# A change to a kernel

A Trainium2 kernel in Tile for eight cores. Each change is traced through the code before it is run; then its result is given, and at the end why.

## The inputs

From the reference program:

~~~python
kernel_name = 'mk_adaln_d1_jaxref_r4_3edea1'
~~~

The reference program's inputs, by name, type and shape, before any split over the cores:

~~~text
L0_attn_x: bfloat16 [8, 1024, 256]
L0_attn_Wq: bfloat16 [256, 256]
L0_attn_bq: bfloat16 [256]
L0_attn_Wk: bfloat16 [256, 256]
L0_attn_bk: bfloat16 [256]
L0_attn_Wv: bfloat16 [256, 256]
L0_attn_bv: bfloat16 [256]
L0_attn_Wp: bfloat16 [256, 256]
L0_attn_bp: bfloat16 [256]
L0_ffn_wqkv: bfloat16 [2, 256, 1536]
L0_ffn_q_scale: bfloat16 [2, 64]
L0_ffn_k_scale: bfloat16 [2, 64]
L0_ffn_wo: bfloat16 [2, 512, 256]
L0_ffn_ln_g: bfloat16 [2, 256]
L0_ffn_ln_b: bfloat16 [2, 256]
L0_ffn_w1: bfloat16 [2, 256, 1364]
L0_ffn_b1: bfloat16 [2, 1364]
L0_ffn_w2: bfloat16 [2, 682, 256]
L0_ffn_b2: bfloat16 [2, 256]
L0_c: bfloat16 [8, 256]
L0_wmod: bfloat16 [256, 1536]
~~~

## The kernel

This version passes the check below.

~~~python
import numpy as np
import ml_dtypes
import concourse.bass as bass
from concourse import mybir
from concourse.masks import make_identity
F32 = mybir.dt.float32
BF = mybir.dt.bfloat16
AF = mybir.ActivationFunctionType
OP = mybir.AluOpType
AX = mybir.AxisListType
NOSYNC = mybir.DependencyInfo(mybir.DependencyClass.NoSync, mybir.DependencyReason.DATA)
T, C, NT, NCH = 1024, 256, 8, 4
H, D = 16, 16
LH, LD = 8, 64
HID = 682
def input_shard_spec():
    ax = ("core_a", "core_b", "hbm")
    return {"L0_attn_x": (ax, None, None), "L0_c": (ax, None)}
class Eng:
    def __init__(self, eng, cost, name, per, fix):
        self.eng, self.cost, self.name, self.per, self.fix = eng, cost, name, per, fix
    def __getattr__(self, op):
        f = getattr(self.eng, op)
        def call(*a, **k):
            o = k.get("out", a[0] if a else None)
            n = 1
            for d in o.shape[1:]:
                n *= d
            if op == "tensor_reduce":
                n = 4 * n + 700
            self.cost[self.name] = self.cost.get(self.name, 0.0) + self.fix + self.per * n
            return f(*a, **k)
        return call
def _rope_tables():
    half = np.arange(0, LD, 2, dtype=np.float64)
    inv = 1.0 / 10000.0 ** (half / LD)
    t = np.arange(T, dtype=np.float64)
    fr = np.concatenate([t[:, None] * inv[None]] * 2, axis=-1)
    base = (half + 0.4 * LD) / (1.4 * LD)
    sc = base[None, :] ** ((t - T // 2) / 64.0)[:, None]
    sc = np.concatenate([sc, sc], axis=-1)
    sg = np.concatenate([-np.ones(LD // 2), np.ones(LD // 2)])[None]
    cos, sin = np.cos(fr), np.sin(fr) * sg
    tab = np.stack([cos * sc * 8.0, cos / sc, sin * sc * 8.0, sin / sc], axis=1)
    tab = tab.reshape(NT, 128, 4, LD).transpose(1, 0, 2, 3)
    return np.ascontiguousarray(tab).astype(ml_dtypes.bfloat16)
def kernel(tc, ins, outs):
    nc = tc.nc
    out = outs[0]
    I = {k[3:]: v for k, v in ins.items()}
    cost = {}
    S, SY, NG = nc.scalar, nc.sync, nc.gpsimd
    V = Eng(nc.vector, cost, "V", 0.0007, 0.09)
    G = Eng(nc.gpsimd, cost, "G", 0.0015, 0.14)
    PE = Eng(nc.tensor, cost, "P", 0.00052, 0.016)
    SA = Eng(nc.scalar, cost, "S", 0.00084, 0.07)
    def bc(ap, shape):
        return ap.to_broadcast(shape)
    with (
        tc.tile_pool(name="cst", bufs=1) as cst,
        tc.tile_pool(name="wk", bufs=2) as wk,
        tc.tile_pool(name="pp", bufs=3) as ppool,
        tc.tile_pool(name="dr", bufs=1, space=bass.MemoryType.DRAM) as drp,
        tc.tile_pool(name="ps", bufs=2, space=bass.MemoryType.PSUM) as ps,
    ):
        def ct(shape, dt, name, tag=None):
            return cst.tile(shape, dt, name=name, tag=tag or name)
        banks = {"a_done": False, "unit": None, "n": 0,
                 "of": {(0, 2): "bb", (1, 0): "ba", (1, 1): "ba", (0, 3): "bc", (1, 2): "bb", (1, 3): "bc"}}
        def bank(tag, shape, dt):
            return ps.tile(shape, dt, name=tag, tag=tag, bufs=2)
        def mmps(shape, dt=F32):
            u = banks["unit"]
            return bank(banks["of"].get(u, "ba") if banks["a_done"] else "ba", shape, dt)
        def scps(shape, dt=F32):
            banks["n"] += 1
            return bank("bb" if banks["n"] % 2 else "bc", shape, dt)
        act = {"since": [], "fence": None}
        def ACT(out_, in_, func, **kw):
            m = SA.activation(out_, in_, func, **kw)
            if func == AF.Copy:
                return m
            if act["fence"] is not None:
                tc.add_manual_dep(m.ins, act["fence"].ins.name, NOSYNC, reason="table set")
            act["since"].append(m)
            return m
        def load_exp_set():
            m = S.preload_act_table_set("natural_log_exp_and_others")
            for a in act["since"]:
                tc.add_manual_dep(m.ins, a.ins.name, NOSYNC, reason="table set")
            act["since"], act["fence"] = [], m
        load_exp_set()
        x = ct([128, NT, C], BF, "x")
        xv = I["attn_x"][0].rearrange("(t p) c -> p t c", p=128)
        RC, RQ, RK, RV = 0, 2, 4, 6
        rowa = ct([8, 128], BF, "rowa")
        wmod = [wk.tile([128, 2, 512], BF, name="wmod", tag="qk", bufs=3) for _ in range(3)]
        wmv = I["wmod"].rearrange("(k p) n -> p k n", p=128)
        wa = {}
        def load_wa(n, eng):
            wa[n] = ct([128, 2, C], BF, n)
            eng.dma_start(out=wa[n][:], in_=I["attn_" + n].rearrange("(k p) n -> p k n", p=128))
        def load_x(c):
            SY.dma_start(out=x[:, 2 * c:2 * c + 2, :], in_=xv[:, 2 * c:2 * c + 2, :])
        S.dma_start(out=rowa[0:2, :], in_=I["c"][0].rearrange("(k p) -> k p", p=128))
        load_x(0)
        for r, n in ((RQ, "bq"), (RK, "bk"), (RV, "bv")):
            S.dma_start(out=rowa[r:r + 2, :], in_=I["attn_" + n].rearrange("(k p) -> k p", p=128))
        SY.dma_start(out=wmod[0][:], in_=wmv[:, :, 0:512])
        load_wa("Wk", SY)
        load_wa("Wq", SY)
        load_x(1)
        load_wa("Wv", SY)
        for j in (1, 2):
            SY.dma_start(out=wmod[j][:], in_=wmv[:, :, j * 512:j * 512 + 512])
        load_wa("Wp", SY)
        bprow = ct([128, C], BF, "bprow")
        SY.dma_start(out=bprow[:], in_=I["attn_bp"][:].partition_broadcast(128))
        load_x(2)
        load_x(3)
        qkrow = ct([128, 2, 2, LD], BF, "qkrow")
        SY.dma_start(out=qkrow[:, :, 0, :], in_=I["ffn_q_scale"][:].partition_broadcast(128))
        SY.dma_start(out=qkrow[:, :, 1, :], in_=I["ffn_k_scale"][:].partition_broadcast(128))
        tabd = nc.inline_tensor(_rope_tables(), "rope_tab")
        tabb = ppool.tile([128, NT, 4, LD], BF, name="tabb", tag="P")
        SY.dma_start(out=tabb[:], in_=tabd[:])
        rowb = ct([32, 128], BF, "rowb")
        G.memset(rowb[:], 0.0)
        wqkv, wo, w1, w2 = [], [], [], []
        b2row = ct([128, 2, C], BF, "b2row")
        for l in range(2):
            wqkv.append(ct([128, 2, 1536], BF, f"wqkv{l}"))
            wo.append(ct([128, 4, C], BF, f"wo{l}"))
            w1.append(ct([128, 2, 12, 128], BF, f"w1{l}"))
            w2.append(ct([128, 6, C], BF, f"w2{l}"))
            tf = w1[l][:].rearrange("p k f n -> p k (f n)")
            G.memset(tf[:, :, 682:768], 0.0)
            G.memset(tf[:, :, 1450:1536], 0.0)
            G.memset(w2[l][:, 5, :], 0.0)
        def load_layer(l):
            SY.dma_start(out=wqkv[l][:], in_=I["ffn_wqkv"][l].rearrange("(k p) n -> p k n", p=128))
            SY.dma_start(out=wo[l][:], in_=I["ffn_wo"][l].rearrange("(k p) n -> p k n", p=128))
            tf = w1[l][:].rearrange("p k f n -> p k (f n)")
            w1v = I["ffn_w1"][l].rearrange("(k p) n -> p k n", p=128)
            SY.dma_start(out=tf[:, :, 0:682], in_=w1v[:, :, 0:682])
            SY.dma_start(out=tf[:, :, 768:1450], in_=w1v[:, :, 682:1364])
            SY.dma_start(out=w2[l][:, 0:5, :], in_=I["ffn_w2"][l, 0:640, :].rearrange("(k p) n -> p k n", p=128))
            SY.dma_start(out=w2[l][0:42, 5, :], in_=I["ffn_w2"][l, 640:682, :])
        load_layer(0)
        SY.dma_start(out=rowb[0:4, :], in_=I["ffn_ln_g"][:].rearrange("l (k p) -> (l k) p", p=128))
        SY.dma_start(out=rowb[4:8, :], in_=I["ffn_ln_b"][:].rearrange("l (k p) -> (l k) p", p=128))
        b1 = I["ffn_b1"]
        for l in range(2):
            for q, o in ((0, 0), (1, HID)):
                r = 8 + 12 * l + 6 * q
                SY.dma_start(out=rowb[r:r + 5, :], in_=b1[l, o:o + 640].rearrange("(k p) -> k p", p=128))
                SY.dma_start(out=rowb[r + 5:r + 6, 0:42], in_=b1[l:l + 1, o + 640:o + 682])
        SY.dma_start(out=b2row[:], in_=I["ffn_b2"][:].partition_broadcast(128))
        load_layer(1)
        def RL(l, what):
            return {"lg": 2 * l, "lb": 4 + 2 * l, "a": 8 + 12 * l, "g": 14 + 12 * l}[what]
        ident = ct([128, 128], BF, "ident")
        make_identity(nc, ident[:])
        par = ct([128, 2], F32, "par")
        pcol = ct([128, 8], F32, "pcol")
        G.memset(pcol[:], 1.0)
        G.affine_select(out=pcol[:], in_=pcol[:], pattern=[[-16, 8]], compare_op=OP.is_ge, fill=0.0, base=0, channel_multiplier=1)
        G.affine_select(out=pcol[:], in_=pcol[:], pattern=[[16, 8]], compare_op=OP.is_ge, fill=0.0, base=15, channel_multiplier=-1)
        maskd = ct([128, 128], BF, "maskd")
        G.memset(maskd[:], 0.0)
        G.affine_select(out=maskd[:], in_=maskd[:], pattern=[[1, 128]], compare_op=OP.is_ge, fill=-1e30, base=0, channel_multiplier=-1)
        mhalf = ct([128, 2], F32, "mhalf")
        V.memset(mhalf[:], -0.5)
        lnb = ct([128, 1], F32, "lnb")
        V.memset(lnb[:], float(0.5 * 16 * np.log(2.0)))
        pta = mmps([128, 8], BF)
        PE.transpose(pta[:], rowa[:], ident[0:8, 0:8])
        pca = ct([128, 8], F32, "pca")
        V.tensor_copy(pca[:], pta[:])
        sg = ct([128, 2], F32, "sg")
        ACT(sg[:], pca[:, 0:2], AF.Exp, scale=-1.0)
        V.tensor_scalar(out=sg[:], in0=sg[:], scalar1=1.0, scalar2=None, op0=OP.add)
        V.reciprocal(sg[:], sg[:])
        sf = ct([128, 2], F32, "sf")
        V.tensor_tensor(out=sf[:], in0=sg[:], in1=pca[:, 0:2], op=OP.mult)
        scol = ct([128, 4], BF, "scol")
        V.tensor_copy(scol[:, 0:2], sf[:])
        V.tensor_tensor(out=scol[:, 2:4], in0=sf[:], in1=scol[:, 0:2], op=OP.subtract)
        mc = mmps([128, 4])
        for j in range(2):
            for ft in range(2):
                for k in range(4):
                    PE.matmul(mc[:, 2 * j + ft:2 * j + ft + 1], lhsT=wmod[0][:, k % 2, j * 256 + ft * 128:j * 256 + ft * 128 + 128],
                              rhs=scol[:, k:k + 1], start=(k == 0), stop=(k == 3))
        sac = ct([128, 4], F32, "sac")
        V.tensor_copy(sac[:, 0:2], mc[:, 0:2])
        V.tensor_scalar(out=sac[:, 2:4], in0=mc[:, 2:4], scalar1=1.0, scalar2=None, op0=OP.add)
        V.tensor_reduce(out=par[:], in_=pcol[:].rearrange("p (a b) -> p b a", b=2), axis=AX.X, op=OP.add)
        bqm = ct([128, 2, 2], F32, "bqm")
        for ft in range(2):
            for p_ in range(2):
                V.tensor_tensor(out=bqm[:, ft, p_:p_ + 1], in0=pca[:, RQ + ft:RQ + ft + 1], in1=par[:, p_:p_ + 1], op=OP.mult)
        mrow = ct([128, 4, C], BF, "mrow")
        ga, sb, cb1, gb = (mrow[:, i, :] for i in range(4))
        bpg = ct([128, C], BF, "bpg")
        wpg = wa["Wp"]
        w2g = w2[1]
        pc = ct([128, 32], F32, "pc")
        tabs = [ct([128, NT, 4, LD], BF, f"tab{l}") for l in range(2)]
        def setup_rows():
            srep = wk.tile([128, 4, 128], BF, name="srep", tag="ge")
            V.tensor_copy(srep[:], bc(scol[:].unsqueeze(2), [128, 4, 128]))
            bvrep = wk.tile([128, 2, 128], BF, name="bvrep", tag="ge")
            V.tensor_copy(bvrep[:], bc(pca[:, RV:RV + 2].unsqueeze(2), [128, 2, 128]))
            bpp = mmps([128, C])
            for k in range(2):
                PE.matmul(bpp[:], lhsT=bvrep[:, k, :], rhs=wa["Wp"][:, k, :], start=(k == 0), stop=(k == 1))
            bpf = wk.tile([128, C], F32, name="bpf", tag="x2", bufs=3)
            V.tensor_tensor(out=bpf[:], in0=bpp[:], in1=bprow[:], op=OP.add)
            bpf2 = wk.tile([128, C], BF, name="bpf2", tag="bpf2", bufs=1)
            V.tensor_copy(bpf2[:], bpf[:])
            for hf in range(2):
                mr = mmps([128, 512])
                for k in range(4):
                    PE.matmul(mr[:], lhsT=srep[:, k, :], rhs=wmod[1 + hf][:, k % 2, :], start=(k == 0), stop=(k == 3))
                g0, o0 = (0, 1) if hf == 0 else (1, 0)
                gsl = mr[:, g0 * 256:g0 * 256 + 256]
                osl = mr[:, o0 * 256:o0 * 256 + 256]
                sgn = wk.tile([128, C], F32, name="sgn", tag="x2", bufs=3)
                mag = wk.tile([128, C], F32, name="mag", tag="x2", bufs=3)
                V.tensor_scalar(out=sgn[:], in0=gsl, scalar1=0.0, scalar2=2.0, op0=OP.is_ge, op1=OP.mult)
                V.tensor_scalar(out=sgn[:], in0=sgn[:], scalar1=-1.0, scalar2=None, op0=OP.add)
                V.tensor_tensor(out=mag[:], in0=gsl, in1=sgn[:], op=OP.mult)
                V.scalar_tensor_tensor(out=mrow[:, 0 if hf == 0 else 3, :], in0=mag[:], scalar=0.25, in1=sgn[:], op0=OP.max, op1=OP.mult)
                if hf == 0:
                    V.tensor_copy(mrow[:, 1, :], osl)
                    V.tensor_tensor(out=bpg[:], in0=bpf2[:], in1=ga, op=OP.mult)
                    V.tensor_tensor(out=wpg[:], in0=wa["Wp"][:], in1=bc(ga.unsqueeze(1), [128, 2, C]), op=OP.mult)
                else:
                    V.tensor_scalar(out=mrow[:, 2, :], in0=osl, scalar1=1.0, scalar2=None, op0=OP.add)
        def setup_tab(l):
            tb = tabs[l]
            for qk in range(2):
                s_ = qkrow[:, l, qk, :]
                G.tensor_tensor(out=tb[:, :, qk, :], in0=tabb[:, :, qk, :], in1=bc(s_.unsqueeze(1), [128, NT, LD]), op=OP.mult)
                for hf in range(2):
                    o, r = hf * 32, (1 - hf) * 32
                    G.tensor_tensor(out=tb[:, :, 2 + qk, o:o + 32], in0=tabb[:, :, 2 + qk, o:o + 32],
                                    in1=bc(s_[:, r:r + 32].unsqueeze(1), [128, NT, 32]), op=OP.mult)
        def setup_cols():
            pt = mmps([128, 32], BF)
            PE.transpose(pt[:], rowb[:], ident[0:32, 0:32])
            V.tensor_copy(pc[:], pt[:])
        rall = ct([128, 256], F32, "rall")
        safe = {"on": False}
        def rstd(mv, n, tag):
            r = wk.tile([128, n], F32, name=tag, tag=tag)
            V.tensor_scalar(out=r[:], in0=mv[:, :, 1], scalar1=1e-5, scalar2=None, op0=OP.add)
            G.tensor_tensor(out=r[:], in0=r[:], in1=mhalf[:, 0:n], op=OP.pow)
            return r
        def layernorm(src, dst, tag):
            mv = wk.tile([128, 2, 2], F32, name="mv", tag="mv" + tag)
            for i in range(2):
                st = wk.tile([128, 6], F32, name="st", tag="st" + tag)
                V.bn_stats(out=st[:], in_=src[i])
                V.bn_aggr(out=mv[:, i, :], in_=st[:])
            r = rstd(mv, 2, "rs" + tag)
            for i in range(2):
                V.tensor_scalar(out=dst[i], in0=src[i], scalar1=mv[:, i, 0:1], scalar2=r[:, i:i + 1], op0=OP.subtract, op1=OP.mult)
        def transpose_chunk(srcs, nk):
            p_ = mmps([128, nk, 256], BF)
            for i in range(2):
                for k in range(nk):
                    PE.transpose(p_[:, k, i * 128:(i + 1) * 128], srcs[i][:, k * 128:(k + 1) * 128], ident[:])
            return p_
        kT = ct([128, 2, T], BF, "kT")
        qM = [ct([128, 2, 4, 2, 256], BF, f"qM{b_}") for b_ in range(2)]
        for q_ in qM:
            G.memset(q_[:], 0.0)
        vA = ct([128, NT, H, D + 1], BF, "vA")
        G.memset(vA[:, :, :, D:D + 1], 1.0)
        x1 = x
        xr = x
        hx = ct([128, NT, C], BF, "hx")
        def a_pre(c):
            tk = slice(c * 256, c * 256 + 256)
            xn = wk.tile([128, 2, C], BF, name="xn", tag="xn")
            layernorm([x[:, 2 * c + i, :] for i in range(2)], [xn[:, i, :] for i in range(2)], "a")
            p_ = transpose_chunk([xn[:, i, :] for i in range(2)], 2)
            hT = wk.tile([128, 2, 256], BF, name="hT", tag="hT")
            for k in range(2):
                V.tensor_scalar(out=hT[:, k, :], in0=p_[:, k, :], scalar1=sac[:, 2 + k:3 + k], scalar2=sac[:, k:k + 1], op0=OP.mult, op1=OP.add)
            for w, isq in (("Wk", 0), ("Wq", 1)):
                pq = mmps([128, 2, 256])
                for ft in range(2):
                    for k in range(2):
                        PE.matmul(pq[:, ft, :], lhsT=wa[w][:, k, ft * 128:ft * 128 + 128], rhs=hT[:, k, :], start=(k == 0), stop=(k == 1))
                if isq:
                    qE = wk.tile([128, 2, 2, 256], BF, name="qE", tag="qE", bufs=1)
                for ft in range(2):
                    if isq:
                        for p2 in range(2):
                            V.tensor_scalar(out=qE[:, p2, ft, :], in0=pq[:, ft, :], scalar1=par[:, p2:p2 + 1], scalar2=bqm[:, ft, p2:p2 + 1], op0=OP.mult, op1=OP.add)
                    else:
                        V.tensor_scalar(out=kT[:, ft, tk], in0=pq[:, ft, :], scalar1=pca[:, RK + ft:RK + ft + 1], scalar2=None, op0=OP.add)
            for g in range(4):
                V.tensor_copy(qM[c % 2][32 * g:32 * g + 32, :, g, :, :].rearrange("p f r t -> p r f t"), qE[32 * g:32 * g + 32])
            pv = mmps([128, 2, 256])
            for i in range(2):
                for k in range(2):
                    PE.matmul(pv[:, i, :], lhsT=hT[:, k, i * 128:(i + 1) * 128], rhs=wa["Wv"][:, k, :], start=(k == 0), stop=(k == 1))
            V.tensor_copy(vA[:, 2 * c:2 * c + 2, :, 0:D], pv[:].rearrange("p i (h d) -> p i h d", d=D))
        def bank_mm(state, out_, lhsT, rhs):
            m = PE.matmul(out_, lhsT=lhsT, rhs=rhs, start=(state["first"] is None), stop=True, skip_group_check=True)
            if state["first"] is None:
                state["first"] = m
            else:
                tc.add_manual_dep(m.ins, state["first"].ins.name, NOSYNC, reason="bank start")
        def safe_weights(rows, scale, sel):
            n = len(rows)
            sf_ = ppool.tile([128, 1024], F32, name="sfs", tag="P")
            for b0 in range(0, n, 4):
                nb = min(4, n - b0)
                sp_ = mmps([128, 512])
                for b_ in range(nb):
                    PE.matmul(sp_[:, b_ * 128:b_ * 128 + 128], lhsT=rows[b0 + b_][0], rhs=rows[b0 + b_][1], start=True, stop=True)
                V.tensor_scalar(out=sf_[:, b0 * 128:(b0 + nb) * 128], in0=sp_[:, 0:nb * 128], scalar1=scale, scalar2=None, op0=OP.mult)
            for b_, kw in sel.items():
                G.affine_select(out=sf_[:, b_ * 128:b_ * 128 + 128], in_=sf_[:, b_ * 128:b_ * 128 + 128],
                                compare_op=OP.is_ge, fill=-3e38, base=0, **kw)
            mx = wk.tile([128, 1], F32, name="mxs", tag="mxs")
            V.tensor_reduce(out=mx[:], in_=sf_[:, 0:n * 128], axis=AX.X, op=OP.max)
            V.tensor_scalar(out=mx[:], in0=mx[:], scalar1=-1.0, scalar2=None, op0=OP.mult)
            pq_ = wk.tile([128, 1024], BF, name="pqs", tag="m1", bufs=3)
            ACT(pq_[:, 0:n * 128], sf_[:, 0:n * 128], AF.Exp, bias=mx[:])
            pt_ = mmps([128, 8, 128], BF)
            for b_ in range(n):
                PE.transpose(pt_[:, b_, :], pq_[:, b_ * 128:(b_ + 1) * 128], ident[:])
            pT = wk.tile([128, 8, 128], BF, name="pTs", tag="m2", bufs=2)
            V.tensor_copy(pT[:, 0:n, :], pt_[:, 0:n, :])
            return pT
        CAUSAL = dict(pattern=[[-1, 128]], channel_multiplier=1)
        WINDOW = dict(pattern=[[1, 128]], channel_multiplier=-1)
        def a_attn(c):
            oT = wk.tile([128, 2, 256], BF, name="oTA", tag="oTA")
            def pv_group(acc, st, half, par_, j, P):
                for kk in range(2):
                    kt = 2 * j + kk
                    for i in range(2):
                        if j == c and kk == 1 and i == 0:
                            continue
                        col = 256 if (j == c and kk == 1) else kk * 256 + i * 128
                        for g in range(4):
                            hl = 2 * g + par_
                            bank_mm(st, acc[:, i, hl, :], P[:, g, col:col + 128], vA[:, kt, half * 8 + hl, :])
            def finish_half(acc, half):
                rl = rall[:, (2 * c + half) * 16:(2 * c + half) * 16 + 16].rearrange("p (i h) -> p i h", i=2)
                V.reciprocal(rl, acc[:, :, :, D])
                ob = wk.tile([128, 2, 8, D], BF, name="ob", tag="ob")
                V.tensor_tensor(out=ob[:], in0=acc[:, :, :, 0:D], in1=bc(rl.unsqueeze(3), [128, 2, 8, D]), op=OP.mult)
                p_ = transpose_chunk([ob[:, i].rearrange("p h d -> p (h d)") for i in range(2)], 1)
                V.tensor_copy(oT[:, half, :], p_[:, 0, :])
            pend = None
            for half in range(2):
                acc = ps.tile([128, 2, 8, D + 1], F32, name="pva", tag="pva", bufs=1)
                st = {"first": None}
                if safe["on"]:
                    for i in range(2):
                        t = 2 * c + i
                        for hl in range(8):
                            rows = [(qM[c % 2][:, half, hl // 2, hl % 2, i * 128:i * 128 + 128], kT[:, half, kt * 128:kt * 128 + 128]) for kt in range(t + 1)]
                            pT = safe_weights(rows, 0.25, {t: CAUSAL})
                            for kt in range(t + 1):
                                bank_mm(st, acc[:, i, hl, :], pT[:, kt, :], vA[:, kt, half * 8 + hl, :])
                    finish_half(acc, half)
                    continue
                for j in range(c + 1):
                    for par_ in range(2):
                        w_ = 512 if j < c else 384
                        P = ppool.tile([128, 4, 512], BF, name="P", tag="P")
                        for g in range(4):
                            sc = scps([128, 512])
                            for kk in range(2):
                                kt = 2 * j + kk
                                q0 = 128 if (j == c and kk == 1) else 0
                                PE.matmul(sc[:, kk * 256:kk * 256 + 256 - q0], lhsT=kT[:, half, kt * 128:kt * 128 + 128],
                                          rhs=qM[c % 2][:, half, g, par_, q0:256], start=True, stop=True)
                            ACT(P[:, g, 0:w_], sc[:, 0:w_], AF.Exp, scale=0.25)
                        if j == c:
                            pd = P[:].rearrange("p g (a b) -> p g a b", b=256)[:, :, :, 0:128]
                            G.affine_select(out=pd, in_=pd, pattern=[[0, 4], [0, 2], [1, 128]],
                                            compare_op=OP.is_ge, fill=0.0, base=0, channel_multiplier=-1)
                        if pend is not None:
                            pv_group(*pend[0])
                            if pend[1]:
                                finish_half(*pend[1])
                        pend = ((acc, st, half, par_, j, P), (acc, half) if (j == c and par_ == 1) else None)
                        yield 2.0 if j == c else 2.4
            if pend is not None:
                pv_group(*pend[0])
                finish_half(*pend[1])
            G.tensor_tensor(out=xr[:, 2 * c:2 * c + 2, :], in0=x[:, 2 * c:2 * c + 2, :], in1=bc(bpg[:].unsqueeze(1), [128, 2, C]), op=OP.add)
            py = mmps([128, 2, 256])
            for i in range(2):
                for k in range(2):
                    PE.matmul(py[:, i, :], lhsT=oT[:, k, i * 128:(i + 1) * 128], rhs=wpg[:, k, :], start=(k == 0), stop=(k == 1))
            V.tensor_tensor(out=x1[:, 2 * c:2 * c + 2, :], in0=py[:], in1=xr[:, 2 * c:2 * c + 2, :], op=OP.add)
            yield 0.5
        def b_pre(c):
            layernorm([x1[:, 2 * c + i, :] for i in range(2)], [hx[:, 2 * c + i, :] for i in range(2)], "b")
            hc = hx[:, 2 * c:2 * c + 2, :]
            G.tensor_tensor(out=hc, in0=hc, in1=bc(cb1.unsqueeze(1), [128, 2, C]), op=OP.mult)
            G.tensor_tensor(out=hc, in0=hc, in1=bc(sb.unsqueeze(1), [128, 2, C]), op=OP.add)
        L = [{"out": [], "ch": []} for l in range(2)]
        qTs = [ct([128, 2, 4, 256], BF, f"qT{b_}") for b_ in range(3)]
        for q_ in qTs:
            G.memset(q_[:], 0.0)
        units = [0]
        def l_qkv(l, c, xin):
            d_, tab = L[l], tabs[l]
            p_ = transpose_chunk([xin[:, i, :] for i in range(2)], 2)
            xT = wk.tile([128, 2, 257], BF, name=f"xT{l}{c}", tag="xT", bufs=4)
            qT = qTs[units[0] % 3]
            units[0] += 1
            kT_ = wk.tile([128, 4, 256], BF, name=f"kTL{l}{c}", tag="kTL", bufs=4)
            vL = wk.tile([128, 2, LH, LD + 1], BF, name=f"vL{l}{c}", tag="vL", bufs=4)
            G.memset(vL[:, :, :, LD:LD + 1], 1.0)
            if c == 0:
                V.memset(xT[:, 1, 0:1], 0.0)
            else:
                V.tensor_copy(xT[:, 1, 0:1], d_["xc"][:])
            d_["ch"].append((xT, qT, kT_, vL))
            for k in range(2):
                V.tensor_copy(xT[:, k, k:256 + k], p_[:, k, :])
            d_["xc"] = wk.tile([128, 1], BF, name=f"xc{l}{c}", tag="xc", bufs=8)
            V.tensor_copy(d_["xc"][:], p_[:, 1, 255:256])
            yield ("set", ("xc", l, c))
            yield 1.0
            ss = wk.tile([128, 2, 16], F32, name=f"ss{l}{c}", tag="ss")
            rn = wk.tile([128, 2, 16], F32, name=f"rn{l}{c}", tag="rn")
            qks = []
            for i in range(2):
                t = 2 * c + i
                tk = slice(i * 128, i * 128 + 128)
                qk = wk.tile([128, 16, LD], BF, name=f"qk{l}{c}", tag="qk", bufs=3)
                for j in range(3):
                    pq = mmps([128, 512])
                    for k in range(2):
                        PE.matmul(pq[:], lhsT=xT[:, k, tk], rhs=wqkv[l][:, k, j * 512:j * 512 + 512], start=(k == 0), stop=(k == 1))
                    if j < 2:
                        ACT(qk[:, 8 * j:8 * j + 8, :], pq[:].rearrange("p (h d) -> p h d", d=LD), AF.Copy)
                    else:
                        if banks["a_done"]:
                            ACT(vL[:, i, :, 0:LD], pq[:].rearrange("p (h d) -> p h d", d=LD), AF.Copy)
                        else:
                            V.tensor_copy(vL[:, i, :, 0:LD], pq[:].rearrange("p (h d) -> p h d", d=LD))
                    yield 1.0
                sq = wk.tile([128, 16, LD], BF, name=f"sq{l}{c}", tag="sq", bufs=1)
                G.tensor_tensor(out=sq[:], in0=qk[:], in1=qk[:], op=OP.mult)
                m1 = wk.tile([128, 2, 8, LD], BF, name=f"m1{l}{c}", tag="m1", bufs=3)
                m2 = wk.tile([128, 2, 8, 2, 32], BF, name=f"m2{l}{c}", tag="m2", bufs=2)
                qv = qk[:].rearrange("p (a h) d -> p a h d", a=2)
                V.tensor_tensor(out=m1[:], in0=qv, in1=bc(tab[:, t, 0:2, :].unsqueeze(2), [128, 2, 8, LD]), op=OP.mult)
                for hf in range(2):
                    o, r = hf * 32, (1 - hf) * 32
                    V.tensor_tensor(out=m2[:, :, :, hf, :], in0=qv[:, :, :, r:r + 32],
                                    in1=bc(tab[:, t, 2:4, o:o + 32].unsqueeze(2), [128, 2, 8, 32]), op=OP.mult)
                V.tensor_tensor(out=m1[:], in0=m1[:], in1=m2[:].rearrange("p a h x d -> p a h (x d)"), op=OP.add)
                V.tensor_reduce(out=ss[:, i, :], in_=sq[:], axis=AX.X, op=OP.add)
                qks.append(m1)
                yield 3.0
            V.tensor_scalar(out=ss[:], in0=ss[:], scalar1=1e-24, scalar2=2e14, op0=OP.max, op1=OP.min)
            ACT(ss[:], ss[:], AF.Ln, scale=65536.0)
            ACT(rn[:], ss[:], AF.Exp, scale=-0.5, bias=lnb[:])
            yield 1.5
            for i in range(2):
                tk = slice(i * 128, i * 128 + 128)
                m1 = qks[i]
                (G if i == 0 else V).tensor_tensor(out=m1[:], in0=m1[:], in1=bc(rn[:, i, :].rearrange("p (a h) -> p a h", a=2).unsqueeze(3), [128, 2, 8, LD]), op=OP.mult)
                yield 1.0
                p2 = mmps([128, 8, 128], BF)
                mf = m1[:].rearrange("p a h d -> p (a h d)")
                for j in range(8):
                    PE.transpose(p2[:, j, :], mf[:, j * 128:(j + 1) * 128], ident[:])
                for s_ in range(2):
                    V.tensor_copy(qT[64 * s_:64 * s_ + 64, s_, :, tk], p2[64 * s_:64 * s_ + 64, 0:4, :])
                ACT(kT_[:, :, tk], p2[:, 4:8, :], AF.Copy)
                yield 1.0
            yield ("set", ("kv", l, c))
        def l_attn(l, c, xin):
            d_ = L[l]
            if c:
                yield ("need", ("kv", l, c - 1))
                yield ("need", ("oc", l, c - 1))
            xT, qT = d_["ch"][c][0:2]
            oT = wk.tile([128, 4, 257], BF, name=f"oTL{l}{c}", tag="oTL", bufs=2)
            if c == 0:
                V.memset(oT[:, :, 0:1], 0.0)
            else:
                V.tensor_copy(oT[:, :, 0:1], d_["oc"][:])
            Ph = []
            lo = 128 if c == 0 else 0
            blks = ([] if c == 0 else [(2 * c - 1, 0, 0, 1)]) + [(2 * c, 128, 0, 2), (2 * c + 1, 384, 1, 1)]
            for hg in range(0 if safe["on"] else 2):
                P = wk.tile([128, 4, 512], BF, name=f"PL{l}{c}", tag="PL", bufs=3)
                Ph.append(P)
                for sp in range(2):
                    hp = 2 * hg + sp
                    scs = [mmps([128, 512]) for _ in range(2)]
                    sts = [{"first": None} for _ in range(2)]
                    for s_ in range(2):
                        bank_mm(sts[s_], scs[s_][:].rearrange("p (a b) -> p a b", b=128)[:, 1:4:2, :], ident[:], bc(maskd[:].unsqueeze(1), [128, 2, 128]))
                    for kt, col, q0, nq in blks:
                        for s_ in range(2):
                            bank_mm(sts[s_], scs[s_][:, col:col + nq * 128], d_["ch"][kt // 2][2][:, hp, (kt % 2) * 128:(kt % 2) * 128 + 128],
                                    qT[:, s_, hp, q0 * 128:(q0 + nq) * 128])
                    for s_ in range(2):
                        ACT(P[:, 2 * sp + s_, lo:512], scs[s_][:, lo:512], AF.Exp)
                    yield 1.5
                pm = P[:].rearrange("p h (a b) -> p h a b", b=256)[:, :, (1 if c == 0 else 0):2, 0:128]
                G.affine_select(out=pm, in_=pm, pattern=[[0, 4], [0, 1 if c == 0 else 2], [-1, 128]],
                                compare_op=OP.is_ge, fill=0.0, base=0, channel_multiplier=1)
                yield 0.5
            obs = []
            for i in range(2):
                t = 2 * c + i
                ob = wk.tile([128, LH, LD], BF, name=f"obL{l}{c}", tag="obL")
                for hh in range(2):
                    pt_ = "pva" if banks["a_done"] and (l, c) in ((0, 2), (0, 3), (1, 3)) else "pvl"
                    acc = ps.tile([128, 4, LD + 1], F32, name=f"{pt_}{l}{c}", tag=pt_, bufs=1)
                    st = {"first": None}
                    for h4 in range(4):
                        h = hh * 4 + h4
                        if safe["on"]:
                            kts = [t - 1, t] if t else [t]
                            rows = [(qT[:, h % 2, h // 2, i * 128:i * 128 + 128], d_["ch"][kt // 2][2][:, h // 2, (kt % 2) * 128:(kt % 2) * 128 + 128]) for kt in kts]
                            pT = safe_weights(rows, 1.0, {len(kts) - 1: CAUSAL, **({0: WINDOW} if t else {})})
                            for n_, kt in enumerate(kts):
                                bank_mm(st, acc[:, h4, :], pT[:, n_, :], d_["ch"][kt // 2][3][:, kt % 2, h, :])
                            continue
                        for kk in range(2):
                            kt = t - 1 + kk
                            if kt < 0:
                                continue
                            col = i * 256 + kk * 128
                            bank_mm(st, acc[:, h4, :], Ph[hh][:, h4, col:col + 128], d_["ch"][kt // 2][3][:, kt % 2, h, :])
                    r0 = 128 + 64 * l + 16 * c + 8 * i + 4 * hh
                    rl = rall[:, r0:r0 + 4]
                    V.reciprocal(rl, acc[:, :, LD])
                    V.tensor_tensor(out=ob[:, hh * 4:hh * 4 + 4, :], in0=acc[:, :, 0:LD], in1=bc(rl.unsqueeze(2), [128, 4, LD]), op=OP.mult)
                    yield 1.2
                obs.append(ob[:].rearrange("p h d -> p (h d)"))
            yield ("set", ("pv", l, c))
            if (l, c) == (1, NCH - 1) and not safe["on"]:
                send_flag()
            p_ = transpose_chunk(obs, 4)
            V.tensor_copy(oT[:, :, 1:257], p_[:])
            d_["oc"] = wk.tile([128, 4, 1], BF, name=f"oc{l}{c}", tag="oc", bufs=8)
            V.tensor_copy(d_["oc"][:], p_[:, :, 255:256])
            yield ("set", ("oc", l, c))
            yield 1.5
            x2 = wk.tile([128, 2, 384], BF, name=f"x2{l}{c}", tag="x2", bufs=3)
            for i in range(2):
                py = mmps([128, 384])
                for k in range(4):
                    PE.matmul(py[:, 0:256], lhsT=oT[:, k, 1 + i * 128:129 + i * 128], rhs=wo[l][:, k, :], start=(k == 0), stop=(k == 3))
                PE.matmul(py[:, 256:384], lhsT=xT[:, 1, i * 128:i * 128 + 128], rhs=ident[:], start=True, stop=False)
                for k in range(4):
                    PE.matmul(py[:, 256:384], lhsT=oT[:, k, i * 128:i * 128 + 128], rhs=wo[l][:, k, 128:256], start=False, stop=(k == 3))
                V.tensor_tensor(out=x2[:, i, 0:256], in0=py[:, 0:256], in1=xin[:, i, :], op=OP.add)
                ACT(x2[:, i, 256:384], py[:, 256:384], AF.Copy)
            d_["x2", c] = x2
            yield 2.0
        def l_ffn(l, c):
            d_ = L[l]
            x2 = d_["x2", c]
            hn = wk.tile([128, 2, C], BF, name=f"hn{l}{c}", tag="hn")
            src = [x2[:, i, :].rearrange("p (a b) -> p a b", b=128)[:, 0:3:2, :] for i in range(2)]
            layernorm(src, [hn[:, i, :].rearrange("p (a b) -> p a b", b=128) for i in range(2)], "f")
            x2r_t = wk.tile([128, 2, C], BF, name=f"x2r{l}{c}", tag="x2r")
            x2r = x2r_t[:]
            G.tensor_tensor(out=x2r, in0=x2[:, :, 0:256], in1=bc(b2row[:, l, :].unsqueeze(1), [128, 2, C]), op=OP.add)
            if l == 1:
                G.tensor_tensor(out=x2r, in0=x2r, in1=bc(gb.unsqueeze(1), [128, 2, C]), op=OP.mult)
                G.tensor_tensor(out=x2r, in0=x2r, in1=x1[:, 2 * c:2 * c + 2, :], op=OP.add)
            yield 2.5
            p_ = transpose_chunk([hn[:, i, :] for i in range(2)], 2)
            h2 = wk.tile([128, 2, 256], BF, name=f"h2{l}{c}", tag="h2")
            for k in range(2):
                V.tensor_scalar(out=h2[:, k, :], in0=p_[:, k, :], scalar1=pc[:, RL(l, "lg") + k:RL(l, "lg") + k + 1],
                                scalar2=pc[:, RL(l, "lb") + k:RL(l, "lb") + k + 1], op0=OP.mult, op1=OP.add)
            yield 1.0
            hid = ge = wk.tile([128, 6, 256], BF, name=f"ge{l}{c}", tag="ge", bufs=2)
            last = None
            prev = act["since"]
            fence = act["fence"]
            gs = []
            for f2 in range(3):
                pg = mmps([128, 2, 256])
                for f in range(2):
                    for k in range(2):
                        PE.matmul(pg[:, f, :], lhsT=w1[l][:, k, 6 + 2 * f2 + f, :], rhs=h2[:, k, :], start=(k == 0), stop=(k == 1))
                for f in range(2):
                    gcol = RL(l, "g") + 2 * f2 + f
                    m = SA.activation(ge[:, 2 * f2 + f, :], pg[:, f, :], AF.Gelu, bias=pc[:, gcol:gcol + 1])
                    if not gs:
                        for a in prev + ([fence] if fence else []):
                            tc.add_manual_dep(m.ins, a.ins.name, NOSYNC, reason="table set")
                    else:
                        tc.add_manual_dep(m.ins, gs[0].ins.name, NOSYNC, reason="table set")
                    gs.append(m)
            act["since"] = gs
            load_exp_set()
            cost["S"] += 2.6
            yield 3.0
            for f2 in range(3):
                pa = mmps([128, 2, 256])
                for f in range(2):
                    for k in range(2):
                        PE.matmul(pa[:, f, :], lhsT=w1[l][:, k, 2 * f2 + f, :], rhs=h2[:, k, :], start=(k == 0), stop=(k == 1))
                for f in range(2):
                    acol = RL(l, "a") + 2 * f2 + f
                    V.scalar_tensor_tensor(out=hid[:, 2 * f2 + f, :], in0=pa[:, f, :], scalar=pc[:, acol:acol + 1], in1=ge[:, 2 * f2 + f, :], op0=OP.add, op1=OP.mult)
                yield 0.8
            py = mmps([128, 2, 256])
            ww = w2[0] if l == 0 else w2g
            for i in range(2):
                for k in range(6):
                    PE.matmul(py[:, i, :], lhsT=hid[:, k, i * 128:(i + 1) * 128], rhs=ww[:, k, :], start=(k == 0), stop=(k == 5))
            o_ = hx[:, 2 * c:2 * c + 2, :] if l == 0 else ct([128, 2, C], BF, f"piece{c}")[:]
            V.tensor_tensor(out=o_, in0=py[:], in1=x2r, op=OP.add)
            d_["out"].append(o_)
            yield 3.0
        ev, order = {}, []
        def stream_a():
            a_pre(0)
            setup_rows()
            a_pre(1)
            setup_tab(0)
            setup_cols()
            for c in range(NCH):
                if c == 1:
                    G.tensor_tensor(out=w2g[:], in0=w2[1][:], in1=bc(gb.unsqueeze(1), [128, 6, C]), op=OP.mult)
                    setup_tab(1)
                yield from a_attn(c)
                b_pre(c)
                yield 3.0
                yield ("set", ("x", 0, c))
                if c + 2 < NCH:
                    a_pre(c + 2)
                    yield 0.5
            banks["a_done"] = True
        def stream_l(l, c, piece_done):
            yield ("need", ("x", l, c))
            if c:
                yield ("need", ("xc", l, c - 1))
            xin = hx[:, 2 * c:2 * c + 2, :] if l == 0 else L[0]["out"][c]
            n = len(order)
            order.append((l, c))
            if n >= 3:
                yield ("need", ("pv",) + order[n - 3])
            yield from l_qkv(l, c, xin)
            yield from l_attn(l, c, xin)
            yield from l_ffn(l, c)
            if l == 0:
                yield ("set", ("x", 1, c))
            else:
                piece_done(c)
        units_of = [None] + [(l, c) for c in range(NCH) for l in range(2)]
        def drive(tasks, bonus):
            q = [[0.0, i, g, None] for i, g in enumerate(tasks)]
            free = {}
            while q:
                run = [t for t in q if t[3] is None or t[3] in ev]
                for t in run:
                    if t[3] is not None:
                        t[0], t[3] = max(t[0], ev[t[3]]), None
                t = min(run, key=lambda t: (t[0] - bonus[t[1]], t[1]))
                cost.clear()
                banks["unit"] = units_of[t[1]]
                try:
                    r = next(t[2])
                except StopIteration:
                    q.remove(t)
                    continue
                if isinstance(r, tuple) and r[0] == "need":
                    t[3] = r[1]
                    continue
                end = t[0] + (0.0 if t[1] == 0 else sum(cost.values()) + 0.2 * len(cost))
                for e, c_ in cost.items():
                    free[e] = max(free.get(e, 0.0), t[0]) + c_
                    end = max(end, free[e])
                t[0] = end
                if isinstance(r, tuple):
                    ev[r[1]] = t[0]
        def reset_act():
            act["since"], act["fence"] = [], None
            load_exp_set()
        evs = [drp.tile([8, 128, 2 * C], BF, name=f"every{c}") for c in range(NCH - 1)] + [ct([128, 8, 2 * C], BF, "every")]
        evf = ct([128, 8, 16], BF, "evf")
        badc = ct([1, 1], mybir.dt.int32, "badc")
        def store(c, ev_, sb):
            for r in range(8):
                SY.dma_start(out=out[r].rearrange("(t p) c -> p t c", p=128)[:, 2 * c:2 * c + 2, :],
                             in_=(ev_[:, r, :] if sb else ev_[r]).rearrange("p (t c) -> p t c", c=C))
        with tc.collective(replica_groups=[list(range(8))], shared_outs=[e[:] for e in evs] + [evf[:]], sems=NCH + 1) as cc:
            def send_flag():
                f1 = ct([128, 256], F32, "f1")
                V.tensor_scalar(out=f1[:], in0=rall[:], scalar1=1e-37, scalar2=None, op0=OP.is_ge)
                V.scalar_tensor_tensor(out=f1[:], in0=rall[:], scalar=1e30, in1=f1[:], op0=OP.is_le, op1=OP.mult)
                f2 = ct([128, 1], F32, "f2")
                V.tensor_reduce(out=f2[:], in_=f1[:], axis=AX.X, op=OP.min)
                f3 = ct([128, 16], BF, "f3")
                V.tensor_scalar(out=f3[:], in0=bc(f2[:], [128, 16]), scalar1=-1.0, scalar2=1.0, op0=OP.mult, op1=OP.add)
                inc = cc.remote_dma_broadcast_einops(evf[:], f3[:], remote_sem=cc.sems[NCH], repeat="R p f -> S p R f")
                cc.wait_inc(cc.sems[NCH], inc, acquire=[evf[:]])
                ones = ct([128, 1], BF, "ones")
                G.memset(ones[:], 1.0)
                fp = mmps([1, 128])
                PE.matmul(fp[:], lhsT=ones[:], rhs=evf[:].rearrange("p r f -> p (r f)"), start=True, stop=True)
                bad = ct([1, 1], F32, "bad")
                V.tensor_reduce(out=bad[:], in_=fp[:], axis=AX.X, op=OP.max)
                V.tensor_copy(badc[:], bad[:])
            def piece_done(c):
                inc = cc.remote_dma_broadcast_einops(evs[c][:], L[1]["out"][c].rearrange("p t c -> p (t c)"), remote_sem=cc.sems[c],
                                                     repeat="R p f -> S R p f" if c < NCH - 1 else "R p f -> S p R f")
                cc.wait_inc(cc.sems[c], inc, acquire=[evs[c][:]])
                store(c, evs[c], c == NCH - 1)
            drive([stream_a()] + [stream_l(l, c, piece_done) for c in range(NCH) for l in range(2)],
                  [0.0] + [0.0 for c in range(NCH) for l in range(2)])
        again = nc.values_load(badc[0:1, 0:1], min_val=0, max_val=1024)
        with tc.If(again != 0):
            safe["on"] = True
            banks["a_done"] = False
            reset_act()
            for d_ in L:
                d_["out"], d_["ch"] = [], []
            for c in range(NCH):
                SY.dma_start(out=x[:, 2 * c:2 * c + 2, :], in_=xv[:, 2 * c:2 * c + 2, :])
            for c in range(NCH):
                a_pre(c)
                for _ in a_attn(c):
                    pass
                b_pre(c)
            for l in range(2):
                for c in range(NCH):
                    xin = hx[:, 2 * c:2 * c + 2, :] if l == 0 else L[0]["out"][c]
                    for g in (l_qkv(l, c, xin), l_attn(l, c, xin), l_ffn(l, c)):
                        for _ in g:
                            pass
            evr = [drp.tile([8, 128, 2 * C], BF, name=f"again{c}") for c in range(NCH)]
            with tc.collective(replica_groups=[list(range(8))], shared_outs=[e[:] for e in evr], sems=NCH) as c2:
                for c in range(NCH):
                    inc = c2.remote_dma_broadcast_einops(evr[c][:], L[1]["out"][c].rearrange("p t c -> p (t c)"), remote_sem=c2.sems[c], repeat="R p f -> S R p f")
                    c2.wait_inc(c2.sems[c], inc, acquire=[evr[c][:]])
                    store(c, evr[c], False)
~~~

## The check

Each version is built for the chip and then run in the instruction-level simulator with its race detector on. The run must end, and the outputs must be finite and agree with the reference within bounds. A version can fail by a data race, a semaphore race, a deadlock, NaN or inf, wrong values, a read of memory that it has not written, or a refusal by the build. The simulator fills memory that was never written with NaN and refuses most reads of bytes that still belong to an earlier tile. Tile gives a tile its slot at its first write; tiles of one tag take their slots in the order in which the code first writes them, while other ready work may be reordered; a deadlock over slots is found when the kernel is built.

## Change 1, to the kernel above

~~~diff
--- before.py
+++ after.py
@@ -78,7 +78,7 @@
         act = {"since": [], "fence": None}
         def ACT(out_, in_, func, **kw):
             m = SA.activation(out_, in_, func, **kw)
-            if func == AF.Copy:
+            if func in (AF.Copy, AF.Square):
                 return m
             if act["fence"] is not None:
                 tc.add_manual_dep(m.ins, act["fence"].ins.name, NOSYNC, reason="table set")
@@ -94,7 +94,7 @@
         xv = I["attn_x"][0].rearrange("(t p) c -> p t c", p=128)
         RC, RQ, RK, RV = 0, 2, 4, 6
         rowa = ct([8, 128], BF, "rowa")
-        wmod = [wk.tile([128, 2, 512], BF, name="wmod", tag="qk", bufs=3) for _ in range(3)]
+        wmod = [wk.tile([128, 2, 512], BF, name="wmod", tag="qk", bufs=5) for _ in range(3)]
         wmv = I["wmod"].rearrange("(k p) n -> p k n", p=128)
         wa = {}
         def load_wa(n, eng):
@@ -169,6 +169,8 @@
         maskd = ct([128, 128], BF, "maskd")
         G.memset(maskd[:], 0.0)
         G.affine_select(out=maskd[:], in_=maskd[:], pattern=[[1, 128]], compare_op=OP.is_ge, fill=-1e30, base=0, channel_multiplier=-1)
+        epst = ct([128, 1], F32, "epst")
+        V.memset(epst[:], 1e-5)
         mhalf = ct([128, 2], F32, "mhalf")
         V.memset(mhalf[:], -0.5)
         lnb = ct([128, 1], F32, "lnb")
@@ -255,6 +257,10 @@
         safe = {"on": False}
         def rstd(mv, n, tag):
             r = wk.tile([128, n], F32, name=tag, tag=tag)
+            if tag == "rsa":
+                ACT(r[:], mv[:, :, 1], AF.Ln, bias=epst[:])
+                ACT(r[:], r[:], AF.Exp, scale=-0.5)
+                return r
             V.tensor_scalar(out=r[:], in0=mv[:, :, 1], scalar1=1e-5, scalar2=None, op0=OP.add)
             G.tensor_tensor(out=r[:], in0=r[:], in1=mhalf[:, 0:n], op=OP.pow)
             return r
@@ -276,7 +282,7 @@
         kT = ct([128, 2, T], BF, "kT")
         qM = [ct([128, 2, 4, 2, 256], BF, f"qM{b_}") for b_ in range(2)]
         for q_ in qM:
-            G.memset(q_[:], 0.0)
+            V.memset(q_[:], 0.0)
         vA = ct([128, NT, H, D + 1], BF, "vA")
         G.memset(vA[:, :, :, D:D + 1], 1.0)
         x1 = x
@@ -331,7 +337,7 @@
             mx = wk.tile([128, 1], F32, name="mxs", tag="mxs")
             V.tensor_reduce(out=mx[:], in_=sf_[:, 0:n * 128], axis=AX.X, op=OP.max)
             V.tensor_scalar(out=mx[:], in0=mx[:], scalar1=-1.0, scalar2=None, op0=OP.mult)
-            pq_ = wk.tile([128, 1024], BF, name="pqs", tag="m1", bufs=3)
+            pq_ = wk.tile([128, 1024], BF, name="pqs", tag="qk", bufs=5)
             ACT(pq_[:, 0:n * 128], sf_[:, 0:n * 128], AF.Exp, bias=mx[:])
             pt_ = mmps([128, 8, 128], BF)
             for b_ in range(n):
@@ -442,32 +448,34 @@
             for i in range(2):
                 t = 2 * c + i
                 tk = slice(i * 128, i * 128 + 128)
-                qk = wk.tile([128, 16, LD], BF, name=f"qk{l}{c}", tag="qk", bufs=3)
+                qk = wk.tile([128, 16, LD], BF, name=f"qk{l}{c}", tag="qk", bufs=5)
+                sq = wk.tile([128, 16, LD], BF, name=f"sq{l}{c}", tag="sq", bufs=2)
                 for j in range(3):
                     pq = mmps([128, 512])
                     for k in range(2):
                         PE.matmul(pq[:], lhsT=xT[:, k, tk], rhs=wqkv[l][:, k, j * 512:j * 512 + 512], start=(k == 0), stop=(k == 1))
+                    pqv = pq[:].rearrange("p (h d) -> p h d", d=LD)
                     if j < 2:
-                        ACT(qk[:, 8 * j:8 * j + 8, :], pq[:].rearrange("p (h d) -> p h d", d=LD), AF.Copy)
+                        ACT(qk[:, 8 * j:8 * j + 8, :], pqv, AF.Copy)
+                        if banks["a_done"]:
+                            ACT(sq[:, 8 * j:8 * j + 8, :], pqv, AF.Square)
+                    elif banks["a_done"]:
+                        ACT(vL[:, i, :, 0:LD], pqv, AF.Copy)
                     else:
-                        if banks["a_done"]:
-                            ACT(vL[:, i, :, 0:LD], pq[:].rearrange("p (h d) -> p h d", d=LD), AF.Copy)
-                        else:
-                            V.tensor_copy(vL[:, i, :, 0:LD], pq[:].rearrange("p (h d) -> p h d", d=LD))
+                        V.tensor_copy(vL[:, i, :, 0:LD], pqv)
                     yield 1.0
-                sq = wk.tile([128, 16, LD], BF, name=f"sq{l}{c}", tag="sq", bufs=1)
-                G.tensor_tensor(out=sq[:], in0=qk[:], in1=qk[:], op=OP.mult)
-                m1 = wk.tile([128, 2, 8, LD], BF, name=f"m1{l}{c}", tag="m1", bufs=3)
+                if not banks["a_done"]:
+                    G.tensor_tensor(out=sq[:], in0=qk[:], in1=qk[:], op=OP.mult)
                 m2 = wk.tile([128, 2, 8, 2, 32], BF, name=f"m2{l}{c}", tag="m2", bufs=2)
                 qv = qk[:].rearrange("p (a h) d -> p a h d", a=2)
-                V.tensor_tensor(out=m1[:], in0=qv, in1=bc(tab[:, t, 0:2, :].unsqueeze(2), [128, 2, 8, LD]), op=OP.mult)
                 for hf in range(2):
                     o, r = hf * 32, (1 - hf) * 32
                     V.tensor_tensor(out=m2[:, :, :, hf, :], in0=qv[:, :, :, r:r + 32],
                                     in1=bc(tab[:, t, 2:4, o:o + 32].unsqueeze(2), [128, 2, 8, 32]), op=OP.mult)
-                V.tensor_tensor(out=m1[:], in0=m1[:], in1=m2[:].rearrange("p a h x d -> p a h (x d)"), op=OP.add)
                 V.tensor_reduce(out=ss[:, i, :], in_=sq[:], axis=AX.X, op=OP.add)
-                qks.append(m1)
+                V.tensor_tensor(out=qv, in0=qv, in1=bc(tab[:, t, 0:2, :].unsqueeze(2), [128, 2, 8, LD]), op=OP.mult)
+                V.tensor_tensor(out=qv, in0=qv, in1=m2[:].rearrange("p a h x d -> p a h (x d)"), op=OP.add)
+                qks.append(qv)
                 yield 3.0
             V.tensor_scalar(out=ss[:], in0=ss[:], scalar1=1e-24, scalar2=2e14, op0=OP.max, op1=OP.min)
             ACT(ss[:], ss[:], AF.Ln, scale=65536.0)
@@ -476,10 +484,10 @@
             for i in range(2):
                 tk = slice(i * 128, i * 128 + 128)
                 m1 = qks[i]
-                (G if i == 0 else V).tensor_tensor(out=m1[:], in0=m1[:], in1=bc(rn[:, i, :].rearrange("p (a h) -> p a h", a=2).unsqueeze(3), [128, 2, 8, LD]), op=OP.mult)
+                (G if i == 0 else V).tensor_tensor(out=m1, in0=m1, in1=bc(rn[:, i, :].rearrange("p (a h) -> p a h", a=2).unsqueeze(3), [128, 2, 8, LD]), op=OP.mult)
                 yield 1.0
                 p2 = mmps([128, 8, 128], BF)
-                mf = m1[:].rearrange("p a h d -> p (a h d)")
+                mf = m1.rearrange("p a h d -> p (a h d)")
                 for j in range(8):
                     PE.transpose(p2[:, j, :], mf[:, j * 128:(j + 1) * 128], ident[:])
                 for s_ in range(2):
@@ -679,7 +687,8 @@
                 cost.clear()
                 banks["unit"] = units_of[t[1]]
                 try:
-                    r = next(t[2])
+                    with tc.high_priority(offset=400 if banks["a_done"] and banks["unit"] in ((0, 2), (0, 3), (1, 3)) else 0):
+                        r = next(t[2])
                 except StopIteration:
                     q.remove(t)
                     continue
~~~

### Trace

1. Hunks in order.
   - `ACT` returns early for `AF.Square` too, so a Square gets no fence edge.
   - `wmod` uses tag "qk" with bufs 5 (was 3).
   - `epst` [128,1] F32 is new, set by `V.memset`.
   - `rstd` for tag "rsa" becomes Ln then Exp on ScalarE.
   - The `qM` memsets move to VectorE.
   - `pqs` moves from tag "m1" to tag "qk".
   - In `l_qkv`, `sq` has 2 bufs and is allocated before the j loop; after `a_done` ScalarE Square fills it from PSUM. `m1` disappears and rope is done in place in `qk`.
   - The normalising multiply and transposes use the view `qv`.
   - `next(t[2])` runs inside `tc.high_priority(...)`.

2. Does space still hold? Tag "qk" tiles are 2048 bytes: two more slots are +4096. `sq` is +2048. Tag "m1" had 3 slots of 2048 and has no user left: -6144. The net is 0 plus `epst`, 32 bytes if padded.
   Main sums: cst tiles about 112,768; tag "P" 3*4096 = 12,288; wk large tags 84,128; small tiles about 2,200; slot rounding 160. The total is about 211,500 against about 212,800 usable. It fits, by about 1.3 KiB.

3. Is the new `rstd` right and legal? `ACT(r[:], mv[:, :, 1], AF.Ln, bias=epst[:])` gives ln(var + 1e-5), and Exp with scale -0.5 gives (var + 1e-5)^-0.5, the same function as the `pow`. `epst` is written at setup, ahead of `a_pre(0)`. The bias is a [128,1] SBUF operand, which the Trainium skill's ScalarE page allows. Both functions are in `natural_log_exp_and_others`, and both calls go through the fence, since func is neither Copy nor Square. Each edge points to an earlier instruction, so no cycle forms. The safe branch calls `reset_act()` first, which reloads the set. This closes.

4. Can a Square run under the wrong table? It carries no edge, so it may land between a Gelu and the reload. The Trainium skill's activation page says cheap functions are filler in every set, and its 1-ULP row places square with identity, relu and abs. Membership of square in each set is not printed by name. The same page says the back end places a load before any activation that needs one, so a miss would cost time more than values. Small residual risk.

5. In-place rope. Order for one i: m2 reads `qv` halves (hf 0, hf 1), the reduce reads `sq`, then `out=qv, in0=qv` times tab, then `qv + m2`. Does anything need the raw qk afterwards? m2 and G's `sq` are issued before the overwrite, and Tile orders the WAR pairs. Output and in0 are the identical pattern, and `tensor_tensor` has no 2-port mode, so no half-split hazard arises. All operands start at partition 0. The later `m1.rearrange(...)` acts on an AP and flattens a, h, d contiguously.

6. Slots of "qk". A unit holds i=0 and i=1 until its transposes. The `n >= 3` need on `pv` keeps at most three units between qkv and pv. The worst interleaving is A0 B0 C0 A1 B1 | C1: five slots hold the first five, A and B own both of theirs and finish, then C1 gets a slot. The three `wmod` tiles go once the `mc` matmuls and `setup_rows` have read them. `m1` had 3 slots with the same lifetime before, so this is looser. `pqs` is one short-lived tile. No cycle.

7. Does the context manager break the driver? `StopIteration` leaves through the `with` and must reach `except StopIteration`. A contextlib manager re-raises a StopIteration thrown into it. The body of `high_priority` is not printed. Offset 400 reorders ready work, but first writes within a tag keep code order and NOSYNC edges still bind.

8. `sq` across a flip of `a_done`. The flag is read at j=0, at j=1, and again at `if not banks["a_done"]`, with a yield after each j. If `stream_a` ends in one of those three gaps, j=0 (or both) writes no Square and the G multiply is skipped: the reduce would read unwritten `sq`. The question is whether any unit sits in those gaps at the flip. This is decided by `drive`, on costs alone.

9. Running `drive` by hand (times in cost units). `a_pre` costs V about 6.75; the first `stream_a` step ends near 18.3. x(0,0) is set near 26, x(0,1) near 57, x(0,2) near 97. Unit (0,0) is in its j steps at 34-38 and 44-49; (0,1) at 65-70 and 76-81. All of these precede the flip.
   `a_attn(3)` has 16 steps of S about 2.0 or 1.57, starting near 97. (0,2) passes its j loops at 99-110 and 115-122; (1,0) at 114-121 and 126-133. (0,1) ends near 145.7 and starts (1,1).

10. At the end: `stream_a` steps 15 and 16 fall near 146-151, its final step near 152, `b_pre` near 153-157, then `("x", 0, 3)`. At that time a tie goes to index 0, so the flip comes before (0,3) starts. (1,1) takes i=0 j steps near 147.5-152.7, tests the still-false flag near 152.7, issues G's `sq`, and its rope step ends near 158. The flip near 155-157 then falls in the rope step, after one test and before the next j=0. i=1 sees True throughout and is filled wholly by Square.
    If rope goes ahead of `b_pre` on V, `b_pre` ends about 4.2 after rope begins, while rope ends 5.2 after; the order holds by about a unit. A few units of error in this estimate would spoil it, so it closes on arithmetic and not on structure.

11. Correction to step 10's reach: (0,3) and (1,2) start after the flip, and (0,2) and (1,0) are past their loops, so (1,1) is the only exposed unit. In the safe branch `banks["a_done"] = False` is set and stays, so G fills `sq` there.

12. Remaining places. The `qM` memsets are issued on V before `a_pre`'s copies into those tiles. The two ScalarE reads of `pq` are ordered on one engine, and Tile keeps the next matmul into that bank behind both. Square writes bf16 to SBUF from fp32 PSUM, which is legal and slightly more exact than squaring rounded qk.

13. Weighing: the only fault that could be met is the half-filled `sq`, a read of unwritten memory (G), and the traced schedule puts the flip just outside the gap. The riskiest new access is `V.tensor_reduce(out=ss[:, i, :], in_=sq[:], ...)`; the line that closes it is `if not banks["a_done"]:`, taken on the value the j loop saw. A pass is expected, with that margin as the main doubt.

Verdict before the run: it passes the check (chance of passing: 66 in 100).

### Result

The version read memory that it had not written, or went out of bounds.

~~~text
concourse.bass_interp.WorkerFailure: Worker process crashed during simulation: 1 (exit code 1), 2 (exit code 1), 3 (exit code 1), 4 (exit code 1), 5 (exit code 1), 6 (exit code 1), 7 (exit code 1), 8 (exit code 1)
Worker 1 raised RuntimeError: Attempt to read data for sbuf tensor sq11_2799 (id: 252) accessed memory that's potentially conflicting with
- sq02_2037 (line 452, id: 206)
(The other workers' errors are in this exception's `raised
~~~

## Trying a fix

Step 8 found this fault, and steps 9 and 10 wrongly timed it away. `sq11_2799` is unit (1,1)'s tile; `sq02_2037`, likely the slot's previous tile, still owns bytes neither Square nor the multiply wrote. One latched flag per tile must decide all three tests. The message is cut after `raised`.

~~~diff
--- before.py
+++ after.py
@@ -451,4 +451,5 @@
                 qk = wk.tile([128, 16, LD], BF, name=f"qk{l}{c}", tag="qk", bufs=5)
                 sq = wk.tile([128, 16, LD], BF, name=f"sq{l}{c}", tag="sq", bufs=2)
+                sq_act = banks["a_done"]
                 for j in range(3):
                     pq = mmps([128, 512])
@@ -458,5 +459,5 @@
                     if j < 2:
                         ACT(qk[:, 8 * j:8 * j + 8, :], pqv, AF.Copy)
-                        if banks["a_done"]:
+                        if sq_act:
                             ACT(sq[:, 8 * j:8 * j + 8, :], pqv, AF.Square)
                     elif banks["a_done"]:
@@ -465,5 +466,5 @@
                         V.tensor_copy(vL[:, i, :, 0:LD], pqv)
                     yield 1.0
-                if not banks["a_done"]:
+                if not sq_act:
                     G.tensor_tensor(out=sq[:], in0=qk[:], in1=qk[:], op=OP.mult)
                 m2 = wk.tile([128, 2, 8, 2, 32], BF, name=f"m2{l}{c}", tag="m2", bufs=2)
~~~

With `sq_act` fixed before the first yield, either two Squares or one multiply covers all 16 heads. The `vL` branch may still see the flip, but both arms write the whole region. No tile or byte is added. The unit at the flip moves work from ScalarE to GpSimd, which can shift the order `drive` chooses. Values after this first stop were never tested; that and a slot cycle are the remaining doubts, both small. Chance of passing: 86 in 100.

The patched version passed the check.

The pass bears out that one choice per `sq` tile cures the fault; no chip run was made. No ordering is added. What is given up is small: a Square for an `i` in progress at the flip. "must decide all three tests" is too strong: an unconditional G multiply after the `j` loop would also write every byte, at the price of the change's Squares. The pass does not show at which yield the flag turned.

## Why change 1 failed

The deciding rule is that a fallback may be skipped only where the writes that it stands in for were all made; one latched value is one way to ensure it. Here each test reads `banks["a_done"]` afresh, and each `yield 1.0` returns to `drive`, which may resume `stream_a` and set it. Before the change one unconditional G multiply wrote all of `sq`. A chip would normalise q with another unit's squares (not run).

The trace in hindsight. Step 8 found the cause exactly, then step 10 dismissed it: "The flip near 155-157 then falls in the rope step", in its own terms "closes on arithmetic and not on structure". The arithmetic was a rough estimate of a greedy schedule about 150 units long, with a margin of about one unit, and step 13 still forecast a pass. Step 13's closing claim is false: `if not banks["a_done"]:` is not taken on the value that the `j` loop saw. Step 11 named the right unit, (1,1).

The printed code settles that nothing ties the flip to a unit's `j` loop: `stream_a` yields 3.0, then a "set", then flips, while a `stream_l` task may be suspended at any of its yields. The `vL` copy also tests the flag, in the kernel before the change and in the patched version, but both arms make the whole write.

Step 2's total rests on lumps, "about 2,200" and "about 112,768", though the claimed margin was 1.3 KiB; only the net change, zero plus `epst`, was shown. Step 6's "with the same lifetime" is false: `m1` was first written after the `j` loop, while the `qk` tile that replaces it is held from its first Copy at `j` = 0, so "looser" does not follow from that comparison. No slot cycle was reported. Step 7 left `high_priority` open, rightly; the patched version passes with that context manager in place.

To carry over. When a generator writes a tile under a shared flag and later skips the fallback write under the same flag, check whether a `yield` between the tests lets another task change it. A margin of about one unit in a hand-run schedule does not close such a gap.
